# A change to a kernel

A Trainium2 kernel in Tile. Each change is traced through the code before it is run; then its result is given, and at the end why.

## The inputs

From the reference program:

~~~python
kernel_name = 'mk_conv_preact_d4_conv_nchw256_9f6c7f'
~~~

The reference program's inputs, by name, type and shape:

~~~text
x: float32 [4, 256, 64, 64]
L0_conv_conv_w: float32 [256, 256]
L0_conv_bn1_g: float32 [256]
L0_conv_bn1_b: float32 [256]
L0_conv_bn1_m: float32 [256]
L0_conv_bn1_v: float32 [256]
L0_conv_dw_w: float32 [256, 1, 3, 3]
L0_conv_dw_b: float32 [256]
L0_conv_dwbn_g: float32 [256]
L0_conv_dwbn_b: float32 [256]
L0_conv_dwbn_m: float32 [256]
L0_conv_dwbn_v: float32 [256]
L0_conv_off_w: float32 [72, 256]
L0_conv_off_b: float32 [72]
L0_conv_mask_w: float32 [36, 256]
L0_conv_mask_b: float32 [36]
L0_conv_inproj_w: float32 [256, 256]
L0_conv_inproj_b: float32 [256]
L0_conv_outproj_w: float32 [256, 256]
L0_conv_outproj_b: float32 [256]
L0_conv_bn2_g: float32 [256]
L0_conv_bn2_b: float32 [256]
L0_conv_bn2_m: float32 [256]
L0_conv_bn2_v: float32 [256]
L0_conv_se_down_w: float32 [64, 256]
L0_conv_se_down_b: float32 [64]
L0_conv_se_up_w: float32 [256, 64]
L0_conv_se_up_b: float32 [256]
L0_conv_fc1_w: float32 [1024, 256]
L0_conv_fc1_b: float32 [1024]
L0_conv_fc2_w: float32 [256, 1024]
L0_conv_fc2_b: float32 [256]
L1_conv_qkv_w: float32 [768, 256, 1, 1]
L1_conv_qkv_bn_scale: float32 [768]
L1_conv_qkv_bn_bias: float32 [768]
L1_conv_agg_dw_w: float32 [768, 1, 5, 5]
L1_conv_agg_dw_b: float32 [768]
L1_conv_agg_pw_w: float32 [768, 1, 1, 1]
L1_conv_agg_pw_b: float32 [768]
L1_conv_proj_w: float32 [256, 512, 1, 1]
L1_conv_proj_bn_scale: float32 [256]
L1_conv_proj_bn_bias: float32 [256]
L2_conv_weights: float32 [589824, 1]
L3_conv_theta_w: float32 [128, 256]
L3_conv_theta_b: float32 [128]
L3_conv_phi_w: float32 [128, 256]
L3_conv_phi_b: float32 [128]
L3_conv_g_w: float32 [128, 256]
L3_conv_g_b: float32 [128]
L3_conv_wz_w: float32 [256, 128]
L3_conv_wz_b: float32 [256]
~~~

## The kernel

This version passes the check below. Parts that the changes do not touch are left out, as marked.

~~~python
from contextlib import ExitStack
from functools import partial
from itertools import cycle
import concourse.bass as bass
import concourse.tile as tile
from concourse import mybir
from concourse.masks import make_identity
F32 = mybir.dt.float32
I32 = mybir.dt.int32
AF = mybir.ActivationFunctionType
ALU = mybir.AluOpType
AX = mybir.AxisListType
PSUM = bass.MemoryType.PSUM
DRAM = bass.MemoryType.DRAM
P = 128
N, C, H, W = 4, 256, 64, 64
HW = H * W
KT = C // P
NB = HW // 512
NT = HW // P
G, PT = 4, 9
Q = G * PT
CT = 8
NCH = NT // CT
RP, WR, UR, BR = 14, 4, 2, 16
RS, BP = RP * PT, RP * BR
BLOCKS = [(p0, min(BP, HW - p0)) for p0 in range(0, HW, BP)]
OB = 16
TY, TX = H + 2, W + 3
SLOPE = 0.01
CONVOLVE, OFFSETS = NB * 17 + 18, NCH * 60
FEED = NB * 40 + 8
LINEAR = 1130
SECOND = 631
EPS_BN = 1e-5
EPS_GN = 1e-5
EPS_ATT = 1e-5
VEC = {}
# ... lines 39 to 48 left out
NVEC = _at
ROWS = {"inproj_b": (0, C), "offmask_b": (C, 3 * Q), "g_b": (C + 3 * Q, P)}
NROWS = C + 3 * Q + P
CON = {"bd": (0, P), "oh": (P, 16), "bx": (P + 16, Q), "by": (P + 16 + Q, CT * Q),
       "gi": (P + 16 + Q + CT * Q, Q), "sel": (P + 16 + 2 * Q + CT * Q, 4 * P),
       "own": (P + 16 + 2 * Q + CT * Q + 4 * P, OB)}
NCON = P + 16 + 2 * Q + CT * Q + 4 * P + OB
class Net:
    def __init__(self, ctx, tc, a, out):
        self.tc, self.nc, self.a, self.out = tc, tc.nc, a, out
        e = ctx.enter_context
        self.cp = e(tc.tile_pool(name="const", bufs=1, side="left"))
        self.gp = e(tc.tile_pool(name="gather", bufs=2, side="left"))
        self.sp2 = e(tc.tile_pool(name="samp", bufs=2, side="left"))
        self.ps1 = e(tc.tile_pool(name="ps1", bufs=1, space=PSUM))
        self.mm = e(tc.tile_pool(name="mm", bufs=3, space=PSUM))
        self.dp = e(tc.tile_pool(name="scratch", bufs=1, space=DRAM))
    def ps(self, name="ps"):
        return self.mm.tile([P, 512], F32, name=name, tag="mm")
    def rsqrt(self, pool, v, eps, cols, name):
        nc = self.nc
        ve = pool.tile([P, cols], F32, name=name + "_ve")
        nc.vector.tensor_scalar(ve, v, eps, None, ALU.add)
        r = pool.tile([P, cols], F32, name=name + "_r")
        nc.scalar.activation(r, ve, AF.Sqrt)
        nc.vector.reciprocal(r, r)
        t = pool.tile([P, cols], F32, name=name + "_t")
# ... lines 76 to 78 left out
        nc.vector.tensor_tensor(r, r, t, ALU.mult)
        return r
    def stats(self, st, x, b):
        for k in range(KT):
            self.nc.vector.bn_stats(st[:, k, b, :], x[:, k])
    def groupnorm(self, pool, st, name):
        nc = self.nc
        mv = pool.tile([P, KT, 2], F32, name=name + "_mv")
# ... lines 87 to 91 left out
        mg = pool.tile([P, KT], F32, name=name + "_mg")
        nc.vector.tensor_copy(mg, pg[:, 0:KT])
        d = pool.tile([P, KT], F32, name=name + "_d")
        nc.vector.tensor_tensor(d, mv[:, :, 0], mg, ALU.subtract)
        nc.vector.tensor_tensor(d, d, d, ALU.mult)
        nc.vector.tensor_tensor(d, d, mv[:, :, 1], ALU.add)
# ... lines 98 to 101 left out
        bi = pool.tile([P, KT], F32, name=name + "_bi")
        nc.vector.scalar_tensor_tensor(bi, mg, -1.0, sc, ALU.mult, ALU.mult)
        yield 4
        return sc, bi
    def folded(self, pool, out, w, sc, bi, name):
        nc = self.nc
        n = w.shape[2] // P
        ps = self.ps(name + "_pb")
        for m in range(n):
            for k in range(KT):
                nc.tensor.matmul(ps[:, m:m + 1], w[:, k, m * P:(m + 1) * P], bi[:, k:k + 1], start=k == 0, stop=k == KT - 1)
        add = pool.tile([P, n], F32, name=name + "_add")
        nc.vector.tensor_copy(add, ps[:, 0:n])
        for k in range(KT):
            nc.scalar.activation(out[:, k], w[:, k], AF.Identity, scale=sc[:, k:k + 1])
        return add
    def block(self, pool, src, b, name, **more):
        t = pool.tile([P, KT, 512], F32, name=name, **more)
        self.nc.sync.dma_start(t, src[:, :, b * 512:(b + 1) * 512])
        return t
    def vec(self, name, i=0, n=1):
        at = VEC[name][0] + i
        return self.v[:, at:at + n]
    def con(self, name):
        at, n = CON[name]
        return self.cn[:, at:at + n]
    def row(self, name):
        at, n = ROWS[name]
        return self.rows[:, at:at + n]
    def leaky(self, pool, out, ps, bias, low):
        nc = self.nc
        t = pool.tile([P, 512], F32, name="lk")
        nc.scalar.activation(t, ps, AF.Identity, bias=low, scale=SLOPE)
        nc.vector.scalar_tensor_tensor(out, ps, bias, t, ALU.add, ALU.max)
    def depthwise(self, acc, src, w, k, rows, cols, r0, bias=None, step=lambda cost: cost):
        nc = self.nc
        for t in range(k * k):
            s = src[:, r0 + t // k:r0 + t // k + rows, t % k:t % k + cols]
            wt = w[:, t:t + 1]
            if t:
                nc.vector.scalar_tensor_tensor(acc, s, wt, acc, ALU.mult, ALU.add)
            elif bias is not None:
                nc.vector.tensor_scalar(acc, s, wt, bias, ALU.mult, ALU.add)
            else:
                nc.vector.tensor_scalar(acc, s, wt, None, ALU.mult)
            if t % 3 == 2 or t == k * k - 1:
                yield step(3.9)
    def setup(self):
        nc, cp, a = self.nc, self.cp, self.a
        self.v = cp.tile([P, NVEC], F32, name="vec")
        nc.sync.dma_start(self.v, a["vec"])
        self.cn = cp.tile([P, NCON], F32, name="con")
        nc.sync.dma_start(self.cn, a["con"])
        self.rows = cp.tile([P, NROWS], F32, name="rows")
        nc.sync.dma_start(self.rows, a["rows"])
        self.ow = cp.tile([P, G, C], F32, name="ow")
        nc.sync.dma_start(self.ow, a["outproj_wT"])
        self.ident = cp.tile([P, P], F32, name="ident")
        make_identity(nc, self.ident)
        self.ones = cp.tile([P, P], F32, name="ones")
        nc.vector.memset(self.ones, 1.0)
        self.bd8 = cp.tile([P, P], F32, name="bd8")
        nc.vector.tensor_scalar(self.bd8, self.con("bd"), 0.125, None, ALU.mult)
        inv = self.rsqrt(cp, self.vec("bn_v", n=6), EPS_BN, 6, "bn")
        nc.vector.tensor_tensor(inv, inv, self.vec("bn_g", n=6), ALU.mult)
        sh = cp.tile([P, 6], F32, name="bn_sh")
        nc.vector.tensor_scalar(sh, self.vec("bn_m", n=6), -1.0, None, ALU.mult)
        nc.vector.tensor_tensor(sh[:, 2:6], sh[:, 2:6], self.vec("dw_b", n=4), ALU.add)
        nc.vector.tensor_tensor(sh, sh, inv, ALU.mult)
        nc.vector.tensor_tensor(sh, sh, self.vec("bn_b", n=6), ALU.add)
        self.inv, self.sh = inv, sh
        self.w5 = self.vec("dw5", n=150).rearrange("p (m t) -> p m t", t=25)
        nc.vector.tensor_tensor(
            self.w5, self.w5, self.vec("agg_pw_w", n=6).unsqueeze(2).to_broadcast([P, 6, 25]), ALU.mult)
        self.w3 = self.vec("dw3", n=18).rearrange("p (k t) -> p k t", t=9)
        nc.vector.tensor_tensor(self.w3, self.w3, inv[:, 2:4].unsqueeze(2).to_broadcast([P, KT, 9]), ALU.mult)
        self.low1 = cp.tile([P, 8], F32, name="low1")
        nc.vector.tensor_scalar(self.low1, self.vec("fc1_b", n=8), SLOPE, None, ALU.mult)
        self.b5 = cp.tile([P, 6], F32, name="b5")
        nc.vector.tensor_tensor(self.b5, self.vec("agg_dw_b", n=6), self.vec("agg_pw_w", n=6), ALU.mult)
        nc.vector.tensor_tensor(self.b5, self.b5, self.vec("agg_pw_b", n=6), ALU.add)
        self.zero = cp.tile([P, TX * 2], F32, name="zero")
        nc.vector.memset(self.zero, 0.0)
        dt = self.dp.tile
        im = range(N)
        self.tab = [dt([G, TY, TX, 2, 64], F32, name=f"tab{n}") for n in im]
        self.y_d = [dt([P, KT, HW], F32, name=f"y{n}") for n in im]
        self.xy_d, self.x2_d, self.x3_d, self.x4_d, self.x5_d = (
            [dt([P, KT, HW], F32, name=f"x{i}{n}") for n in im] for i in range(1, 6))
        self.s_d = [dt([HW * PT + 2 * RS, G * 5], F32, name=f"sd{n}") for n in im]
        for n in im:
            nc.sync.dma_start(self.s_d[n][HW * PT:].rearrange("(p r) f -> p (r f)", r=2), self.zero[0:RS, 0:G * 10])
        self.w2_d = dt([P, KT, 9, C], F32, name="w2")
    def binarise(self):
        nc = self.nc
        with self.tc.tile_pool(name="bin", bufs=1, side="right") as sp:
            w = sp.tile([P, KT, 9, C], F32, name="w")
            nc.sync.dma_start(w, self.a["w2T"])
            t = sp.tile([P, KT * 9, C], F32, name="t")
            wf = w.rearrange("p k t o -> p (k t) o")
            nc.vector.scalar_tensor_tensor(t, wf, -1.0, wf, ALU.mult, ALU.max)
            ps = self.ps()
            for i in range(KT * 9):
                nc.tensor.matmul(ps[:, 0:C], self.ones, t[:, i, :], start=i == 0, stop=i == KT * 9 - 1)
            scale = sp.tile([P, C], F32, name="scale")
            nc.vector.tensor_scalar(scale, ps[:, 0:C], 1.0 / (C * 9), None, ALU.mult)
            s = sp.tile([P, KT * 9, C], F32, name="s")
            nc.vector.tensor_scalar(t, wf, 0.0, None, ALU.is_lt)
            nc.vector.scalar_tensor_tensor(s, wf, 0.0, t, ALU.is_gt, ALU.subtract)
            nc.vector.tensor_tensor(s, s, scale.unsqueeze(1).to_broadcast([P, KT * 9, C]), ALU.mult)
            nc.vector.tensor_scalar(t, wf, -1.0, 1.0, ALU.max, ALU.min)
            nc.vector.tensor_tensor(s, s, t, ALU.subtract)
            nc.vector.tensor_tensor(s, s, t, ALU.add)
            nc.sync.dma_start(self.w2_d.rearrange("p k t o -> p (k t) o"), s)
    def weights(self, pool):
        nc = self.nc
        w = {}
        for key, name, n in (("cw", "conv_wT", C), ("iw", "inproj_wT", C), ("mw", "offmask_wT", 3 * Q)):
            w[key] = pool.tile([P, KT, n], F32, name=key)
            nc.sync.dma_start(w[key], self.a[name])
        ps = self.ps()
        for m in range(KT):
            dg = pool.tile([P, P], F32, name=f"dg{m}")
            nc.vector.tensor_scalar(dg, self.ident, self.inv[:, m:m + 1], None, ALU.mult)
            nc.tensor.matmul(ps[:, m * P:(m + 1) * P], self.ones, dg, start=True, stop=True)
        for k in range(KT):
            nc.vector.tensor_tensor(w["cw"][:, k], w["cw"][:, k], ps[:, 0:C], ALU.mult)
        return w
    def convolve(self, n, w, sp, bp, pads, used):
        nc, a = self.nc, self.a
        src = a["x"][n].rearrange("(k p) s -> p k s", p=P)
        st = sp.tile([P, KT, NB, 6], F32, name="st")
        for b in range(NB):
            self.stats(st, self.block(bp, src, b, "x", bufs=4), b)
            yield 1.5
        sc, bi = yield from self.groupnorm(sp, st, "g0")
        cw = sp.tile([P, KT, C], F32, name="cwf")
        sh = self.folded(sp, cw, w["cw"], sc, bi, "g0")
        nc.vector.tensor_tensor(sh, sh, self.sh[:, 0:KT], ALU.add)
        low = sp.tile([P, KT], F32, name="low")
        nc.vector.tensor_scalar(low, sh, SLOPE, None, ALU.mult)
        yield 4
        tab, z = self.tab[n], self.zero
# ... lines 245 to 248 left out
            for xx in (0, TX - 2, TX - 1):
                nc.sync.dma_start(tab[g, 1:TY - 2, xx].rearrange("y s c -> y (s c)"), z[0:TY - 3, 0:P])
                nc.sync.dma_start(tab[g, 0, xx:xx + 1, 1, :], z[0:1, 0:64])
                nc.sync.dma_start(tab[g, TY - 2, xx:xx + 1, 0, :], z[0:1, 0:64])
        yield 2
        new = lambda c: self.padded(bp, KT, 18, 1, c, bufs=3)
        own = {0: new(0)}
        rw = lambda v: v.rearrange("p (r w) -> p r w", w=W)
        def convolved(b, x, yb, m):
            ps = self.ps()
            for k in range(KT):
                nc.tensor.matmul(ps, cw[:, k, m * P:(m + 1) * P], x[:, k], start=k == 0, stop=k == KT - 1)
            self.leaky(bp, yb[:, m], ps, sh[:, m:m + 1], low[:, m:m + 1])
            self.spread({c: p[:, m] for c, p in own.items()}, rw(yb[:, m]), b, 1)
        def projected(b, x, yb, xo, j2):
            ps = self.ps().rearrange("p (j o) -> p j o", o=C)
            for j in range(2):
                at = (2 * j2 + j) * P
                for k in range(KT):
                    nc.tensor.matmul(ps[:, j], yb[:, k, at:at + P], w["iw"][:, k], start=k == 0, stop=k == KT - 1)
            nc.vector.tensor_tensor(xo[:, 2 * j2:2 * j2 + 2, :], ps,
                                    self.row("inproj_b").unsqueeze(1).to_broadcast([P, 2, C]), ALU.add)
            nc.vector.scalar_tensor_tensor(x[:, j2], yb[:, j2], self.vec("fc2_b", j2), x[:, j2], ALU.add, ALU.add)
            if not j2:
                return
            nc.sync.dma_start(self.xy_d[n][:, :, b * 512:(b + 1) * 512], x)
            for r in range(2):
                for s in range(2):
                    for j in range(4):
                        yi = 8 * b + 2 * j + r + 1 - s
                        nc.sync.dma_start(
                            tab[:, yi, 1:W + 1, s, :].rearrange("g x c -> x g c"),
                            xo[r * 64:(r + 1) * 64, j, :].rearrange("p (g c) -> p g c", g=G))
        last = None
        for b in range(NB + 1):
            if b < NB:
                c, h = divmod(b, 2)
                if h and c + 1 < NCH:
                    while len(pads) - len(used) > 1:
                        yield 0
                    own[c + 1] = new(c + 1)
                x = self.block(bp, src, b, "x", bufs=4)
                yb = bp.tile([P, KT, 512], F32, name="yc")
            for m in range(KT):
                if b < NB:
                    convolved(b, x, yb, m)
                    if m:
                        nc.sync.dma_start(self.y_d[n][:, :, b * 512:(b + 1) * 512], yb)
                    yield 4
                if last:
                    if not m:
                        xo = bp.tile([P, 4, C], F32, name="xo")
                    projected(*last, xo, m)
                    yield 4
            last = b, x, yb
            if b < NB and b and not h:
                pads.append((n, c - 1, own.pop(c - 1)))
        pads.append((n, NCH - 1, own.pop(NCH - 1)))
    def shifts(self, images, mw, bp, pads, used):
        for i in range(len(images) * NCH):
            while i >= len(pads):
                yield 0
            yield from self.offsets(*pads[i], mw, bp, used)
    def padded(self, pool, k, rows, pad, c, name="pad", **more):
        t = pool.tile([P, k, rows, W + 2 * pad], F32, name=name, **more)
        edges = [t[:, :, :, 0:pad], t[:, :, :, W + pad:]]
        edges += [t[:, :, 0:pad, pad:W + pad]] * (c == 0) + [t[:, :, rows - pad:, pad:W + pad]] * (c == NCH - 1)
        for v in edges:
            self.nc.vector.memset(v, 0.0)
        return t
    def spread(self, pads, v, b, pad, first=None):
        nc = self.nc
        c, h = divmod(b, 2)
        own = pads[c][:, pad + 8 * h:pad + 8 * h + 8, pad:W + pad]
        if first:
            first(own)
        else:
            nc.scalar.copy(own, v)
        if h and c + 1 < NCH:
            nc.scalar.copy(pads[c + 1][:, 0:pad, pad:W + pad], (own if first else v)[:, 8 - pad:8])
        if c and not h:
            nc.scalar.copy(pads[c - 1][:, 16 + pad:, pad:W + pad], (own if first else v)[:, 0:pad])
    def offsets(self, n, c, y, mw, bp, used):
        nc = self.nc
        t = bp.tile([P, KT, 1024], F32, name="t", bufs=1)
        for k in range(KT):
            acc = self.ps1.tile([P, 16, W], F32, name="agg", tag="agg")
            yield from self.depthwise(acc, y[:, k], self.w3[:, k], 3, 16, W, 0, bias=self.sh[:, 2 + k:3 + k])
            yield 2
            nc.scalar.activation(t[:, k], acc.rearrange("p r w -> p (r w)"), AF.Identity, scale=SLOPE)
            yield 2
            nc.vector.tensor_tensor(t[:, k], acc.rearrange("p r w -> p (r w)"), t[:, k], ALU.max)
            yield 3
        used.append(c)
        off = bp.tile([P, CT, 2 * Q], F32, name="off")
        ml = bp.tile([P, CT, Q], F32, name="ml")
        for h in range(2):
            ps = self.ps().rearrange("p (j o) -> p j o", o=P)
            for j in range(4):
                at = (4 * h + j) * P
                for k in range(KT):
                    nc.tensor.matmul(ps[:, j, 0:3 * Q], t[:, k, at:at + P], mw[:, k], start=k == 0, stop=k == KT - 1)
            ob = self.row("offmask_b").unsqueeze(1).to_broadcast([P, 4, 3 * Q])
            nc.vector.tensor_tensor(off[:, 4 * h:4 * h + 4], ps[:, :, 0:2 * Q], ob[:, :, 0:2 * Q], ALU.add)
            nc.vector.tensor_tensor(ml[:, 4 * h:4 * h + 4], ps[:, :, 2 * Q:3 * Q], ob[:, :, 2 * Q:3 * Q], ALU.add)
            yield 3
        yield from self.coordinates(bp, n, c, off, ml)
    def coordinates(self, bp, n, c, off, ml):
        nc = self.nc
        M = CT * Q
        loc = bp.tile([P, 2, M], F32, name="loc")
        o4 = off.rearrange("p t (q d) -> p t q d", d=2)
        tq = lambda v: v.rearrange("p (t q) -> p t q", q=Q)
        nc.vector.tensor_tensor(tq(loc[:, 0]), o4[:, :, :, 0],
                                self.con("bx").unsqueeze(1).to_broadcast([P, CT, Q]), ALU.add)
        nc.vector.scalar_tensor_tensor(tq(loc[:, 1]), o4[:, :, :, 1], float(2 * CT * c), tq(self.con("by")), ALU.add, ALU.add)
        nc.vector.tensor_scalar(loc, loc, -1.0, float(W), ALU.max, ALU.min)
        li = bp.tile([P, 2, M], I32, name="li")
        nc.vector.tensor_copy(li, loc)
        f0 = bp.tile([P, 2, M], F32, name="f0")
        nc.vector.tensor_copy(f0, li)
        gt = bp.tile([P, 2, M], F32, name="gt")
        nc.vector.tensor_tensor(gt, f0, loc, ALU.is_gt)
        nc.vector.tensor_tensor(f0, f0, gt, ALU.subtract)
        nc.vector.tensor_tensor(loc, loc, f0, ALU.subtract)
        w0 = gt
        nc.vector.tensor_scalar(w0, loc, -1.0, 1.0, ALU.mult, ALU.add)
        t1 = bp.tile([P, M], F32, name="t1")
        nc.vector.scalar_tensor_tensor(t1, f0[:, 1], float(TX), f0[:, 0], ALU.mult, ALU.add)
        sd = bp.tile([P, CT, PT, G * 5], F32, name="sd")
        gq = lambda v: v.rearrange("p (t g q) -> p t g q", g=G, q=PT)
        nc.vector.tensor_tensor(
            sd.bitcast(I32)[:, :, :, 0:G].rearrange("p t q g -> p t g q"), gq(t1),
            self.con("gi").rearrange("p (g q) -> p g q", q=PT).unsqueeze(1).to_broadcast([P, CT, G, PT]), ALU.add)
        yield 7
        mg = ml.rearrange("p t (g q) -> p (t g) q", q=PT)
        mx = bp.tile([P, CT * G], F32, name="mx")
        bc = lambda v: v.unsqueeze(2).to_broadcast([P, CT * G, PT])
        nc.vector.tensor_reduce(mx, mg, AX.X, ALU.max)
        nc.vector.tensor_tensor(mg, mg, bc(mx), ALU.subtract)
        nc.scalar.activation(mg, mg, AF.Exp)
        yield 3
        nc.vector.tensor_reduce(mx, mg, AX.X, ALU.add)
        nc.vector.reciprocal(mx, mx)
        nc.vector.tensor_tensor(mg, mg, bc(mx), ALU.mult)
# ... lines 394 to 396 left out
        for xt, wx in ((0, w0[:, 0]), (1, loc[:, 0])):
            ax = bp.tile([P, M], F32, name="ax")
# ... lines 399 to 405 left out
    def sample(self, n, ssum):
        nc, sp = self.nc, self.sp2
        table = self.tab[n].rearrange("g y x s c -> (g y x) (s c)")
        blocks, images, at, dp, dT, po, later = {}, {}, {}, {}, {}, {}, {}
        def halves(name):
            t = self.ps1.tile([P, 2, 256], F32, name=name, tag=name)
            return cycle([t[:, 0], t[:, 1]])
        accs, dps = halves("acc"), halves("dp")
        def load(b):
            p0, np_ = BLOCKS[b]
            whole, part = np_ // RP, np_ % RP
            nr = whole + (part > 0)
            sl = sp.tile([P, BR, G * 5], F32, name="sl")
            rows = self.s_d[n][p0 * PT:p0 * PT + nr * RS, :].rearrange("(r p) f -> p r f", p=RS)
            more = self.s_d[n][p0 * PT + RS:p0 * PT + (nr + 1) * RS, :].rearrange("(r p) f -> p r f", p=RS)
            nc.sync.dma_start(sl[0:RS, 0:nr], rows)
            nc.sync.dma_start(sl[RS:P, 0:nr], more[0:P - RS])
            rounds = [(r, RP) for r in range(whole)] + [(whole, part)] * (part > 0)
            blocks[b] = sl, rounds
        def weigh(b, r):
            sl, rounds = blocks[b]
            nu = min(WR, len(rounds) - r)
            wm = self.gp.tile([P, WR, 4 * G, OB], F32, name="wm")
            sh = [P, nu, 4 * G, OB]
            nc.vector.tensor_tensor(
                wm[:, 0:nu], self.con("own").unsqueeze(1).unsqueeze(1).to_broadcast(sh),
                sl[:, r:r + nu, G:].unsqueeze(3).to_broadcast(sh), ALU.mult)
            return wm
        def gathered(sl, wm, acc, r):
            r4, acc = r % WR, acc[:, r % UR * P:(r % UR + 1) * P]
            g = self.gp.tile([P, G, 256], F32, name="g", bufs=7)
            for i in range(G):
                nc.gpsimd.indirect_dma_start(
                    out=g[:, i, :], out_offset=None, in_=table,
                    in_offset=bass.IndirectOffsetOnAxis(ap=sl.bitcast(I32)[:, r, i:i + 1], axis=0))
            for x in range(2):
                for i in range(G):
                    nc.tensor.matmul(acc[32 * i:32 * i + 32, :], wm[:, r4, 4 * i + 2 * x:4 * i + 2 * x + 2, :],
                                     g[:, i, x * P:(x + 1) * P], start=x == 0, stop=x == 1)
        def moved(acc, nu, u):
            at[u] = sp.tile([P, UR, P], F32, name="at")
            nc.scalar.copy(at[u].rearrange("p v c -> p (v c)")[:, 0:nu * P], acc[:, 0:nu * P])
        def turned(nu, u):
            dp[u] = next(dps).rearrange("p (v g s o) -> p v g s o", v=UR, g=G, s=2)
            for v in range(nu):
                nc.tensor.transpose(dp[u][:, v].rearrange("p g s o -> p (g s o)"), at[u][:, v], self.ident)
        def spread(unit, b, u):
            if b not in dT:
                p0, np_ = BLOCKS[b]
                dT[b] = sp.tile([P, G, BP], F32, name="dT", bufs=1)
                images[b] = sp.tile([P, KT, BP], F32, name="yb")
                nc.sync.dma_start(images[b][:, :, 0:np_], self.y_d[n][:, :, p0:p0 + np_])
            full = sum(1 for _, m in unit if m == RP)
            for v0, v1, m in ((0, full, RP), (full, len(unit), unit[-1][1])):
                for s in range(2):
                    if v0 < v1:
                        hs = slice(64 * s, 64 * s + 64)
                        q0 = RP * (unit[0][0] + v0)
                        nc.scalar.copy(
                            dT[b][hs, :, q0:q0 + m * (v1 - v0)].rearrange("p g (v o) -> p g v o", o=m),
                            dp[u][hs, v0:v1, :, s, 0:m].rearrange("p v g o -> p g v o"))
        def project(b, m):
            np_ = BLOCKS[b][1]
            po[m] = self.ps("po")
            for k in range(G):
                nc.tensor.matmul(po[m][:, 0:np_], self.ow[:, k, m * P:(m + 1) * P], dT[b][:, k, 0:np_], start=k == 0, stop=k == G - 1)
        def add(b, m):
            ym = images[b][:, m, 0:BLOCKS[b][1]]
            nc.vector.tensor_tensor(ym, po[m][:, 0:BLOCKS[b][1]], ym, ALU.add)
        def finish(b, m):
            p0, np_ = BLOCKS[b]
            ym = images[b][:, m, 0:np_]
            nc.scalar.activation(ym, ym, AF.Identity, bias=self.sh[:, 4 + m:5 + m],
                                 scale=self.inv[:, 4 + m:5 + m], accum_out=ssum[:, m, b:b + 1])
            if m == KT - 1:
                nc.sync.dma_start(self.x2_d[n][:, :, p0:p0 + np_], images[b][:, :, 0:np_])
# ... lines 482 to 513 left out
    def feedforward(self, n, ssum, st):
        nc, tc, a = self.nc, self.tc, self.a
        with tc.tile_pool(name=f"fa{n}", bufs=1, side="right") as sp, \
                tc.tile_pool(name=f"fb{n}", bufs=2, side="right") as bp:
            f1 = sp.tile([P, KT, 4 * C], F32, name="f1")
            nc.sync.dma_start(f1, a["fc1_wT"])
            f2 = sp.tile([P, 4 * KT, C], F32, name="f2")
            nc.sync.dma_start(f2, a["fc2_wT"])
            sd = sp.tile([P, KT, 64], F32, name="sd")
            nc.sync.dma_start(sd, a["se_down_wT"])
            su = sp.tile([64, C], F32, name="su")
            nc.sync.dma_start(su, a["se_up_wT"])
            mean = sp.tile([P, KT], F32, name="mean")
# ... lines 527 to 531 left out
            dn = sp.tile([64, 1], F32, name="dn")
            nc.scalar.activation(dn, ps[0:64, 0:1], AF.Relu, bias=self.vec("se_down_b")[0:64])
            yield 2
            ex = sp.tile([P, KT], F32, name="ex")
# ... lines 536 to 542 left out
            for b in range(NB):
                x2 = self.block(bp, self.x2_d[n], b, "x2f")
                xy = self.block(bp, self.xy_d[n], b, "xyf")
                hm = bp.tile([P, 4 * KT, 512], F32, name="hm", bufs=1)
# ... lines 547 to 561 left out
    def layer1(self, n, st, st2):
# ... lines 563 to 565 left out
        with tc.tile_pool(name=f"la{n}", bufs=1, side="right") as sp, \
                tc.tile_pool(name=f"lb{n}", bufs=2, side="right") as bp:
            qw = sp.tile([P, KT, 3 * C], F32, name="qw")
            nc.sync.dma_start(qw, a["qkv_wT"])
            pw = sp.tile([P, 4, C], F32, name="pw")
# ... lines 571 to 576 left out
            ln = sp.tile([P, 4, P], F32, name="ln")
            ld = sp.tile([P, 4, 64], F32, name="ld")
            nc.vector.memset(ld, 0.0)
            later = []
            def step(cost):
                if later:
                    later.pop(0)()
                return cost
            def rows(tiles, seen):
                new = lambda c: [self.padded(bp, 1, 20, 2, c, f"pad{i}", bufs=3) for i in range(2)]
                pads = {0: new(0)}
                for b in range(NB):
# ... lines 589 to 593 left out
                    for i, t in enumerate(tiles):
# ... lines 595 to 599 left out
                        if seen:
                            v = bp.tile([P, 512], F32, name="v", tag=f"v{i}")
# ... lines 602 to 613 left out
            def aggregate(pd, i, name, func, **more):
                acc = self.ps1.tile([P, 16, W], F32, name="agg", tag="agg")
                yield from self.depthwise(acc, pd, self.w5[:, i], 5, 16, W, 0, bias=self.b5[:, i:i + 1], step=step)
                v = bp.tile([P, 16, W], F32, name=name, tag="ag", bufs=3)
                nc.scalar.activation(v, acc, func, **more)
                yield step(2)
                return v
            for t in range(2):
                ks = sp.tile([P, 2, NB], F32, name=f"ks{t}")
                sums = {}
                sums[0] = self.ps1.tile([P, 2, P], F32, name="vk", tag="vk")
                def outer(kind, kv, vv, first, last):
                    at = [slice(i, i + 256) for i in range(0, kv.shape[1], 256)]
                    kts = []
                    def turned(cs):
                        pt = self.ps("pt").rearrange("p (s j c) -> p s j c", s=2, j=2)
                        for j in range(2):
                            nc.tensor.transpose(pt[:, 0, j], kv[:, cs][:, j * P:(j + 1) * P], self.ident)
                            nc.tensor.transpose(pt[:, 1, j], vv[:, cs][:, j * P:(j + 1) * P], self.ident)
                        kts.append(bp.tile([P, 2, 2, P], F32, name="kt", tag="kt", bufs=4))
                        nc.scalar.copy(kts[-1], pt)
                    def added(i):
                        for j in range(2):
                            nc.tensor.matmul(sums[0][:, kind], kts[i][:, 0, j], kts[i][:, 1, j],
                                             start=first and i + j == 0, stop=last and i + 1 == len(at) and j == 1,
                                             skip_group_check=True)
                    def both(i):
                        if i < len(at):
                            turned(at[i])
                        if i:
                            added(i - 1)
# ... lines 645 to 656 left out
                for kind in range(2):
                    j = 2 * kind + t
                    nc.vector.tensor_tensor(ln[:, j], sums[0][:, kind], self.con("bd"), ALU.mult)
                    kk = sp.tile([P, 1], F32, name=f"kk{j}")
                    nc.vector.tensor_reduce(kk, ks[:, kind, 0:(NB, NCH)[kind]], AX.X, ALU.add)
                    nc.vector.tensor_scalar(ld[:, j, 16 * j:16 * j + 16], self.con("oh"), kk, None, ALU.mult)
            def output(c, qp, aq):
                qh = [[q[:, 2 + 8 * h:10 + 8 * h, 2:W + 2] for q in qp] + [v[:, 8 * h:8 * h + 8, :] for v in aq] for h in range(2)]
                rd, xv, ot = [], [], {}
                def dens():
                    pd = self.ps("den")
                    for h in range(2):
                        for j in range(4):
                            nc.tensor.matmul(pd[64 * h:64 * h + 64], ld[:, j], qh[h][j], start=j == 0, stop=j == 3)
                    rd.append(bp.tile([P, 512], F32, name="rd", tag="v1"))
                    nc.vector.tensor_scalar(rd[0], pd, EPS_ATT, None, ALU.add)
                    nc.vector.reciprocal(rd[0], rd[0])
                def head(h, j):
                    if not j:
                        xv.append(self.block(bp, self.x3_d[n], 2 * c + h, "xq", bufs=1))
                    pn = self.ps("num")
                    nc.tensor.matmul(pn, ln[:, j], qh[h][j], start=True, stop=True)
                    hs = slice(64 * h, 64 * h + 64)
                    pb = self.ps("rden")
                    nc.tensor.matmul(pb, self.con("sel")[hs, j * P:(j + 1) * P], rd[0][hs], start=True, stop=True)
                    ot[h, j] = bp.tile([P, 512], F32, name="ot", tag="kt", bufs=4)
                    nc.scalar.copy(ot[h, j], pn)
                    nc.vector.tensor_tensor(ot[h, j], ot[h, j], pb, ALU.mult)
                def proj(h, m):
                    b, x = 2 * c + h, xv[h]
                    ps = self.ps()
                    for j in range(4):
                        nc.tensor.matmul(ps, pw[:, j, m * P:(m + 1) * P], ot[h, j], start=j == 0, stop=j == 3)
                    r = bp.tile([P, 512], F32, name="pr", tag="v0")
                    nc.scalar.activation(r, ps, AF.Relu, bias=self.vec("proj_b", m), scale=self.vec("proj_s", m))
                    nc.vector.tensor_tensor(x[:, m], x[:, m], r, ALU.add)
                    if m == KT - 1:
                        self.stats(st2, x, b)
                        nc.sync.dma_start(self.x4_d[n][:, :, b * 512:(b + 1) * 512], x)
# ... lines 696 to 709 left out
    def layer2(self, n, st, st3):
        nc, tc = self.nc, self.tc
        with tc.tile_pool(name=f"ca{n}", bufs=1, side="left") as sp, \
                tc.tile_pool(name=f"cb{n}", bufs=2, side="left") as bp:
            w = sp.tile([P, KT, 9, C], F32, name="w2")
# ... lines 715 to 717 left out
            for b in range(NB):
                lo, hi = max(8 * b - 1, 0), min(8 * b + 9, H)
                xp = bp.tile([P, KT, 10, W + 2], F32, name="xp")
# ... lines 721 to 723 left out
                for k in range(KT):
                    v = xp[:, k, lo - 8 * b + 1:hi - 8 * b + 1, 1:W + 1]
                    nc.sync.dma_start(v, self.x4_d[n][:, k, lo * W:hi * W].rearrange("p (r w) -> p r w", w=W))
                    nc.scalar.activation(v, v, AF.Identity, bias=bi[:, k:k + 1], scale=sc[:, k:k + 1])
                xv = self.block(bp, self.x4_d[n], b, "x4")
                def leave(m, ps, xv, b):
                    nc.vector.tensor_tensor(xv[:, m], xv[:, m], ps, ALU.add)
                    if m == KT - 1:
                        self.stats(st3, xv, b)
                        nc.sync.dma_start(self.x5_d[n][:, :, b * 512:(b + 1) * 512], xv)
                for m in range(KT):
                    ps = self.ps()
                    for i in range(KT * 9):
# ... lines 737 to 739 left out
                        if i % 3 == 2:
                            if before:
                                before.pop()()
                            yield 2.7
                    before.append(partial(leave, m, ps, xv, b))
            before.pop()()
    def layer3(self, n, st):
        nc, tc, a = self.nc, self.tc, self.a
        M = HW // 4
        with tc.tile_pool(name=f"na{n}", bufs=1, side="left") as sp, \
                tc.tile_pool(name=f"nb{n}", bufs=2, side="left") as bp:
            tw = sp.tile([P, KT, P], F32, name="tw")
            nc.sync.dma_start(tw, a["theta_wT"])
            fw = sp.tile([P, KT, P], F32, name="fw")
            nc.sync.dma_start(fw, a["phi_wT"])
            gw = sp.tile([P, KT, P], F32, name="gw")
            nc.sync.dma_start(gw, a["g_wT"])
            ww = sp.tile([P, C], F32, name="ww")
            nc.sync.dma_start(ww, a["wz_wT"])
            sc, bi = yield from self.groupnorm(sp, st, "g3")
            sc1 = sp.tile([P, KT], F32, name="sc1")
            nc.vector.tensor_scalar(sc1, sc, 1.0, None, ALU.add)
            bi1 = sp.tile([P, KT], F32, name="bi1")
            nc.vector.tensor_tensor(bi1, bi, self.vec("wz_b", n=2), ALU.add)
            bb = sp.tile([P, KT, P], F32, name="bb")
            ps = self.ps()
            for k in range(KT):
                nc.vector.tensor_scalar(bb[:, k], self.ones, bi[:, k:k + 1], None, ALU.mult)
                nc.tensor.matmul(ps[:, 0:P], bb[:, k], gw[:, k], start=k == 0, stop=k == KT - 1)
            gb = sp.tile([P, P], F32, name="gb")
# ... lines 770 to 775 left out
            for k in range(KT):
                nc.scalar.activation(gw[:, k], gw[:, k], AF.Identity, scale=sc[:, k:k + 1])
            th = sp.tile([P, HW], F32, name="th")
            ph = sp.tile([P, M], F32, name="ph")
            gt = sp.tile([P, 8, P], F32, name="gt")
            for b in range(NB):
                x = self.block(bp, self.x5_d[n], b, "x5")
                ps = self.ps()
                for k in range(KT):
                    nc.tensor.matmul(ps, tw[:, k], x[:, k], start=k == 0, stop=k == KT - 1)
                nc.scalar.activation(th[:, b * 512:(b + 1) * 512], ps, AF.Identity, bias=tb)
                m1 = bp.tile([P, KT, 256], F32, name="m1", tag="pe")
                v = x.rearrange("p k (x d) -> p k x d", d=2)
                nc.vector.tensor_tensor(m1, v[:, :, :, 0], v[:, :, :, 1], ALU.max)
                v = m1.rearrange("p k (r d x) -> p k r d x", d=2, x=W // 2)
                xq = bp.tile([P, KT, P], F32, name="xq", tag="m2")
                nc.vector.tensor_tensor(xq.rearrange("p k (r x) -> p k r x", x=W // 2),
                                        v[:, :, :, 0], v[:, :, :, 1], ALU.max)
                yield 4
                ps = self.ps()
                for k in range(KT):
                    nc.tensor.matmul(ps[:, 0:P], fw[:, k], xq[:, k], start=k == 0, stop=k == KT - 1)
                for k in range(KT):
                    nc.tensor.matmul(ps[:, P:2 * P], xq[:, k], gw[:, k], start=k == 0, stop=k == KT - 1)
                nc.scalar.activation(ph[:, b * P:(b + 1) * P], ps[:, 0:P], AF.Identity, bias=fb)
                nc.vector.tensor_tensor(gt[:, b], ps[:, P:2 * P], gb, ALU.add)
                yield 2
            tv = th.rearrange("p (n j) -> p j n", j=NT)
            for b in range(NB):
                m2 = bp.tile([P, 512], F32, name="m2")
                for j in range(4):
                    s = [self.ps("s") for _ in range(2)]
                    mx = bp.tile([P, 3], F32, name="mx3")
                    for i in range(2):
                        nc.tensor.matmul(s[i], tv[:, 4 * b + j], ph[:, i * 512:(i + 1) * 512], start=True, stop=True)
                        nc.vector.tensor_reduce(mx[:, i:i + 1], s[i], AX.X, ALU.max)
                    nc.vector.tensor_scalar(mx[:, 2:3], mx[:, 0:1], mx[:, 1:2], -1.0, ALU.max, ALU.mult)
                    yield 1.5
                    pe = bp.tile([P, M], F32, name="pe")
                    den = bp.tile([P, 3], F32, name="den3")
                    for i in range(2):
                        nc.scalar.activation(pe[:, i * 512:(i + 1) * 512], s[i], AF.Exp, bias=mx[:, 2:3], accum_out=den[:, i:i + 1])
                    yield 2
                    nc.vector.tensor_tensor(den[:, 2:3], den[:, 0:1], den[:, 1:2], ALU.add)
                    nc.vector.reciprocal(den[:, 2:3], den[:, 2:3])
                    pT = bp.tile([P, 8, P], F32, name="pT")
# ... lines 822 to 831 left out
                    yield 3
                r = self.block(bp, self.x5_d[n], b, "x5")
                for k in range(KT):
                    ps = self.ps()
                    nc.tensor.matmul(ps, ww[:, k * P:(k + 1) * P], m2, start=True, stop=True)
                    nc.scalar.activation(r[:, k], r[:, k], AF.Identity, bias=bi1[:, k:k + 1], scale=sc1[:, k:k + 1])
                    nc.vector.tensor_tensor(r[:, k], r[:, k], ps, ALU.add)
                nc.sync.dma_start(self.out[n, :, b * 512:(b + 1) * 512].rearrange("(k p) s -> p k s", p=P), r)
    def run(self):
        self.setup()
        self.binarise()
        tile = lambda name, shape, bufs: self.sp2.tile(shape, F32, name=name, bufs=bufs)
        stats = lambda: {i: tile(f"st{i}", [P, KT, NB, 6], 2) for i in (1, 2, 3)}
        ssum = [tile(f"ssum{n}", [P, KT, len(BLOCKS)], 1) for n in range(N)]
        st = {}
        def feed(n):
            st[n] = stats()
            return self.feedforward(n, ssum[n], st[n][1])
        linear = lambda n: self.layer1(n, st[n][1], st[n][2])
        def second(n):
            yield from self.layer2(n, st[n][2], st[n][3])
            yield from self.layer3(n, st[n][3])
        def beside(steps, number, *works):
            spent, open_ = [0] * len(works), set(range(len(works)))
            def advance(share):
                for j in sorted(open_):
                    work, total, lo, hi = works[j]
                    while j in open_ and lo <= share and spent[j] < total * (share - lo) / (hi - lo) or share >= hi:
                        cost = next(work, None)
                        if cost is None:
                            open_.discard(j)
                        if not cost:
                            break
                        spent[j] += cost
            for i, _ in enumerate(steps, 1):
                advance(i / number)
            while open_:
                advance(float("inf"))
        rounds = sum(-(-n_ // RP) for _, n_ in BLOCKS)
        E = mybir.EngineType
        ordered = lambda: self.tc.manual_schedule(engines={E.PE, E.DVE, E.Activation, E.Pool})
        with self.tc.tile_pool(name="pw", bufs=1, side="right") as wp, \
                self.tc.tile_pool(name="pa", bufs=1, side="right") as sp, \
                self.tc.tile_pool(name="pb", bufs=2, side="right") as bp:
            w = self.weights(wp)
            def prepare(images):
                pads, used = [], []
                n = len(images)
                return [((y for i in images for y in self.convolve(i, w, sp, bp, pads, used)), n * CONVOLVE, 0, 1 - 0.12 / n),
                        (self.shifts(images, w["mw"], bp, pads, used), n * OFFSETS, 0.2 / n, 1)]
            beside(range(64), 64, *prepare([0]))
            with ordered():
                beside(self.sample(0, ssum[0]), rounds, *prepare(list(range(1, N))))
        behind = lambda n: [(feed(n), FEED, 0, 0.2), (linear(n), LINEAR, 0.2, 1)]
        with ordered():
            beside(self.sample(1, ssum[1]), rounds, *behind(0))
            for n in range(2, N):
                beside(self.sample(n, ssum[n]), rounds, *behind(n - 1), (second(n - 2), SECOND, 0.2, 1))
        beside(range(64), 64, *behind(N - 1), (second(N - 2), SECOND, 0.2, 1))
        for _ in second(N - 1):
            pass
def build(tc, a, out):
    with ExitStack() as ctx:
        Net(ctx, tc, a, out).run()
def arrays(x, **w):
    import numpy as np
    l0, l1, l3 = "L0_conv_", "L1_conv_", "L3_conv_"
    asc = np.ascontiguousarray
    def lhsT(m):
        o, i = m.shape
        return asc(m.T.reshape(i // P, P, o).transpose(1, 0, 2))
    def cols(v):
        return v.reshape(-1, P).T
    perm = np.arange(3 * C).reshape(32, 3, 8).transpose(1, 0, 2).ravel()
    bn = ("bn1", "dwbn", "bn2")
# ... lines 907 to 924 left out
    con = {
# ... lines 926 to 929 left out
        "gi": np.broadcast_to((q // PT) * TY * TX + TX + 1, (P, Q)),
        "own": p[:, None] // PT == np.arange(OB)[None],
        "sel": (p[:, None, None] % 64 == 16 * np.arange(4)[None, :, None] + p[None, None] // 8).reshape(P, -1),
    }
    rows = np.concatenate([w[l0 + "inproj_b"], w[l0 + "off_b"], w[l0 + "mask_b"], w[l3 + "g_b"]])
    return {
# ... lines 936 to 942 left out
        "outproj_wT": asc(np.tile(w[l0 + "outproj_w"].T.reshape(G, 64, C).transpose(1, 0, 2), (2, 1, 1))),
# ... lines 944 to 948 left out
        "proj_wT": lhsT(w[l1 + "proj_w"].reshape(C, 2 * C)),
        "w2T": asc(w["L2_conv_weights"].reshape(C, KT, P, 9).transpose(2, 1, 3, 0)),
        "theta_wT": lhsT(w[l3 + "theta_w"]),
        "phi_wT": lhsT(w[l3 + "phi_w"]),
# ... lines 953 to 955 left out
def kernel(**inputs):
    import numpy as np
    import concourse.bacc as bacc
    from concourse.bass_utils import run_bass_kernel_spmd
    sent = arrays(**{k: np.asarray(v) for k, v in inputs.items()})
    nc = bacc.Bacc("TRN2", target_bir_lowering=False, num_devices=1)
    a = {k: nc.dram_tensor(f"in_{k}", v.shape, mybir.dt.from_np(v.dtype), kind="ExternalInput").ap()
         for k, v in sent.items()}
    out = nc.dram_tensor("out", (N, C, HW), F32, kind="ExternalOutput").ap()
    with tile.TileContext(nc) as tc:
        build(tc, a, out)
    r = run_bass_kernel_spmd(nc, [{f"in_{k}": v for k, v in sent.items()}], core_ids=[0])
    return r.results[0]["out"].reshape(N, C, H, W)
~~~

## The check

Each version is built for the chip and then run in the instruction-level simulator with its race detector on. The run must end, and the outputs must be finite and agree with the reference within bounds. A version can fail by a data race, a semaphore race, a deadlock, NaN or inf, wrong values, a read of memory that it has not written, or a refusal by the build. The simulator fills memory that was never written with NaN and refuses most reads of bytes that still belong to an earlier tile. Tile gives a tile its slot at its first write; tiles of one tag take their slots in the order in which the code first writes them, while other ready work may be reordered; a deadlock over slots is found when the kernel is built.

## Change 1, to the kernel above

~~~diff
--- before.py
+++ after.py
@@ -28,7 +28,7 @@
 OB = 16
 TY, TX = H + 2, W + 3
 SLOPE = 0.01
-CONVOLVE, OFFSETS = NB * 17 + 18, NCH * 60
+CONVOLVE, OFFSETS, BINARY = NB * 13 + 18, 60, 56
 FEED = NB * 40 + 8
 LINEAR = 1130
 SECOND = 631
@@ -194,25 +194,42 @@
         self.w2_d = dt([P, KT, 9, C], F32, name="w2")
     def binarise(self):
         nc = self.nc
-        with self.tc.tile_pool(name="bin", bufs=1, side="right") as sp:
-            w = sp.tile([P, KT, 9, C], F32, name="w")
-            nc.sync.dma_start(w, self.a["w2T"])
-            t = sp.tile([P, KT * 9, C], F32, name="t")
-            wf = w.rearrange("p k t o -> p (k t) o")
-            nc.vector.scalar_tensor_tensor(t, wf, -1.0, wf, ALU.mult, ALU.max)
+        parts = [(k, slice(t, t + 3)) for k in range(KT) for t in range(0, 9, 3)]
+        with self.tc.tile_pool(name="bin", bufs=1, side="left") as sp, \
+                self.tc.tile_pool(name="bin2", bufs=2, side="left") as bp:
+            def real(part):
+                k, t = part
+                w = bp.tile([P, 3, C], F32, name="w")
+                nc.sync.dma_start(w, self.a["w2T"][:, k, t])
+                return w
+            sums = sp.tile([P, 6, C], F32, name="sums")
+            for i, part in enumerate(parts):
+                w = real(part)
+                yield 1
+                t = bp.tile([P, 3, C], F32, name="t")
+                nc.vector.scalar_tensor_tensor(t, w, -1.0, w, ALU.mult, ALU.max)
+                nc.vector.tensor_reduce(sums[:, i], t.rearrange("p t o -> p o t"), AX.X, ALU.add)
+                yield 2
             ps = self.ps()
-            for i in range(KT * 9):
-                nc.tensor.matmul(ps[:, 0:C], self.ones, t[:, i, :], start=i == 0, stop=i == KT * 9 - 1)
+            for i in range(6):
+                nc.tensor.matmul(ps[:, 0:C], self.ones, sums[:, i], start=i == 0, stop=i == 5)
             scale = sp.tile([P, C], F32, name="scale")
-            nc.vector.tensor_scalar(scale, ps[:, 0:C], 1.0 / (C * 9), None, ALU.mult)
-            s = sp.tile([P, KT * 9, C], F32, name="s")
-            nc.vector.tensor_scalar(t, wf, 0.0, None, ALU.is_lt)
-            nc.vector.scalar_tensor_tensor(s, wf, 0.0, t, ALU.is_gt, ALU.subtract)
-            nc.vector.tensor_tensor(s, s, scale.unsqueeze(1).to_broadcast([P, KT * 9, C]), ALU.mult)
-            nc.vector.tensor_scalar(t, wf, -1.0, 1.0, ALU.max, ALU.min)
-            nc.vector.tensor_tensor(s, s, t, ALU.subtract)
-            nc.vector.tensor_tensor(s, s, t, ALU.add)
-            nc.sync.dma_start(self.w2_d.rearrange("p k t o -> p (k t) o"), s)
+            nc.scalar.activation(scale, ps[:, 0:C], AF.Copy, scale=1.0 / (C * 9))
+            yield 2
+            for part in parts:
+                w = real(part)
+                yield 1
+                t = bp.tile([P, 3, C], F32, name="t")
+                s = bp.tile([P, 3, C], F32, name="s")
+                nc.vector.tensor_scalar(t, w, 0.0, None, ALU.is_lt)
+                nc.vector.scalar_tensor_tensor(s, w, 0.0, t, ALU.is_gt, ALU.subtract)
+                nc.vector.tensor_tensor(s, s, scale.unsqueeze(1).to_broadcast([P, 3, C]), ALU.mult)
+                yield 3
+                nc.vector.tensor_scalar(t, w, -1.0, 1.0, ALU.max, ALU.min)
+                nc.vector.tensor_tensor(s, s, t, ALU.subtract)
+                nc.vector.tensor_tensor(s, s, t, ALU.add)
+                nc.sync.dma_start(self.w2_d[:, part[0], part[1]], s)
+                yield 3
     def weights(self, pool):
         nc = self.nc
         w = {}
@@ -252,20 +269,33 @@
                 nc.sync.dma_start(tab[g, TY - 2, xx:xx + 1, 0, :], z[0:1, 0:64])
         yield 2
         new = lambda c: self.padded(bp, KT, 18, 1, c, bufs=3)
-        own = {0: new(0)}
         rw = lambda v: v.rearrange("p (r w) -> p r w", w=W)
+        later, now = {}, 0
+        def after(lag, f, *args):
+            later.setdefault(now + lag, []).append(partial(f, *args))
         def convolved(b, x, yb, m):
             ps = self.ps()
             for k in range(KT):
                 nc.tensor.matmul(ps, cw[:, k, m * P:(m + 1) * P], x[:, k], start=k == 0, stop=k == KT - 1)
-            self.leaky(bp, yb[:, m], ps, sh[:, m:m + 1], low[:, m:m + 1])
+            t = bp.tile([P, 512], F32, name="lk")
+            after(1, lambda: nc.scalar.activation(t, ps, AF.Identity, bias=low[:, m:m + 1], scale=SLOPE))
+            after(2, lambda: nc.vector.scalar_tensor_tensor(yb[:, m], ps, sh[:, m:m + 1], t, ALU.add, ALU.max))
+            after(3, spread, b, yb, m)
+        def spread(b, yb, m):
             self.spread({c: p[:, m] for c, p in own.items()}, rw(yb[:, m]), b, 1)
+            if m:
+                nc.sync.dma_start(self.y_d[n][:, :, b * 512:(b + 1) * 512], yb)
+                c, h = divmod(b, 2)
+                for ready in [c - 1] * (b > 0 and not h) + [c] * (b == NB - 1):
+                    pads.append((n, ready, own.pop(ready)))
         def projected(b, x, yb, xo, j2):
             ps = self.ps().rearrange("p (j o) -> p j o", o=C)
             for j in range(2):
                 at = (2 * j2 + j) * P
                 for k in range(KT):
                     nc.tensor.matmul(ps[:, j], yb[:, k, at:at + P], w["iw"][:, k], start=k == 0, stop=k == KT - 1)
+            after(1, added, b, x, yb, xo, j2, ps)
+        def added(b, x, yb, xo, j2, ps):
             nc.vector.tensor_tensor(xo[:, 2 * j2:2 * j2 + 2, :], ps,
                                     self.row("inproj_b").unsqueeze(1).to_broadcast([P, 2, C]), ALU.add)
             nc.vector.scalar_tensor_tensor(x[:, j2], yb[:, j2], self.vec("fc2_b", j2), x[:, j2], ALU.add, ALU.add)
@@ -279,33 +309,36 @@
                         nc.sync.dma_start(
                             tab[:, yi, 1:W + 1, s, :].rearrange("g x c -> x g c"),
                             xo[r * 64:(r + 1) * 64, j, :].rearrange("p (g c) -> p g c", g=G))
-        last = None
-        for b in range(NB + 1):
-            if b < NB:
-                c, h = divmod(b, 2)
-                if h and c + 1 < NCH:
-                    while len(pads) - len(used) > 1:
-                        yield 0
-                    own[c + 1] = new(c + 1)
-                x = self.block(bp, src, b, "x", bufs=4)
-                yb = bp.tile([P, KT, 512], F32, name="yc")
-            for m in range(KT):
+        def steps():
+            last = None
+            for b in range(NB + 2):
                 if b < NB:
-                    convolved(b, x, yb, m)
-                    if m:
-                        nc.sync.dma_start(self.y_d[n][:, :, b * 512:(b + 1) * 512], yb)
-                    yield 4
-                if last:
-                    if not m:
-                        xo = bp.tile([P, 4, C], F32, name="xo")
-                    projected(*last, xo, m)
-                    yield 4
-            last = b, x, yb
-            if b < NB and b and not h:
-                pads.append((n, c - 1, own.pop(c - 1)))
-        pads.append((n, NCH - 1, own.pop(NCH - 1)))
-    def shifts(self, images, mw, bp, pads, used):
-        for i in range(len(images) * NCH):
+                    x = self.block(bp, src, b, "x", bufs=4)
+                    yb = bp.tile([P, KT, 512], F32, name="yc", bufs=3)
+                for m in range(KT):
+                    if b < NB:
+                        if not m and (not b or b % 2 and b // 2 + 1 < NCH):
+                            need[now + 2] = (b + 1) // 2
+                        convolved(b, x, yb, m)
+                    yield 2
+                    if last and last[0] < NB:
+                        if not m:
+                            xo = bp.tile([P, 4, C], F32, name="xo")
+                        projected(*last, xo, m)
+                    yield 2
+                last = b, x, yb
+        own, need = {}, {}
+        for cost in steps():
+            yield cost
+            now += 1
+            if now in need:
+                while len(own) + len(pads) - len(used) > 2:
+                    yield 0
+                own[need[now]] = new(need[now])
+            for f in later.pop(now, ()):
+                f()
+    def shifts(self, first, last, mw, bp, pads, used):
+        for i in range(first, last):
             while i >= len(pads):
                 yield 0
             yield from self.offsets(*pads[i], mw, bp, used)
@@ -839,7 +872,6 @@
                 nc.sync.dma_start(self.out[n, :, b * 512:(b + 1) * 512].rearrange("(k p) s -> p k s", p=P), r)
     def run(self):
         self.setup()
-        self.binarise()
         tile = lambda name, shape, bufs: self.sp2.tile(shape, F32, name=name, bufs=bufs)
         stats = lambda: {i: tile(f"st{i}", [P, KT, NB, 6], 2) for i in (1, 2, 3)}
         ssum = [tile(f"ssum{n}", [P, KT, len(BLOCKS)], 1) for n in range(N)]
@@ -874,17 +906,15 @@
                 self.tc.tile_pool(name="pa", bufs=1, side="right") as sp, \
                 self.tc.tile_pool(name="pb", bufs=2, side="right") as bp:
             w = self.weights(wp)
-            def prepare(images):
-                pads, used = [], []
-                n = len(images)
-                return [((y for i in images for y in self.convolve(i, w, sp, bp, pads, used)), n * CONVOLVE, 0, 1 - 0.12 / n),
-                        (self.shifts(images, w["mw"], bp, pads, used), n * OFFSETS, 0.2 / n, 1)]
-            beside(range(64), 64, *prepare([0]))
+            pads, used = [], []
+            convolved = (y for i in range(1, N) for y in self.convolve(i, w, sp, bp, pads, used))
+            shifted = lambda first, last: (self.shifts(first, last, w["mw"], bp, pads, used), (last - first) * OFFSETS)
+            beside(range(64), 64, (self.convolve(0, w, sp, bp, pads, used), CONVOLVE, 0, 1), (*shifted(0, 1), 0.3, 1))
             with ordered():
-                beside(self.sample(0, ssum[0]), rounds, *prepare(list(range(1, N))))
+                beside(self.sample(0, ssum[0]), rounds, (convolved, (N - 1) * CONVOLVE, 0, 0.96), (*shifted(1, N * NCH), 0, 1))
         behind = lambda n: [(feed(n), FEED, 0, 0.2), (linear(n), LINEAR, 0.2, 1)]
         with ordered():
-            beside(self.sample(1, ssum[1]), rounds, *behind(0))
+            beside(self.sample(1, ssum[1]), rounds, (self.binarise(), BINARY, 0, 0.2), *behind(0))
             for n in range(2, N):
                 beside(self.sample(n, ssum[n]), rounds, *behind(n - 1), (second(n - 2), SECOND, 0.2, 1))
         beside(range(64), 64, *behind(N - 1), (second(N - 2), SECOND, 0.2, 1))
~~~

### Trace

1. Hunks in order.
 - Constants: CONVOLVE is now NB\*13+18, OFFSETS 60 per chunk, BINARY 56. These are pacing numbers only.
 - `binarise` becomes a generator with left-side pools `bin` and `bin2` (tags `w`, `t`, `s`, two slots each; `sums`, `scale` single), one `mm` bank, and writes to `w2_d` in six parts.
 - `convolve`: the activation and max of `convolved`, the new `spread`, and `added`, which reads the bank of `projected`, are delayed through `later`. `yc` gets three slots, pads are made through `need`, and `steps` has NB+2 trips.
 - `shifts` takes a chunk range.
 - `run`: only chunk 0 is shifted before `sample(0)`, and chunks 1 to 15 run beside it. `binarise` runs beside `sample(1)`.

2. `binarise` shapes. `sums[:, i]` is [P, C], and the reduce over `"p t o -> p o t"` gives [P, C]. Parts i = 0..5 write all six columns of `sums` before `for i in range(6)` reads them. Their total is the same sum of |w| over 18 slices, in another order. The scaling moves to ScalarE, which may read PSUM and apply an immediate scale. Each sign part is [P, 3, C], with `scale` broadcast to match. `self.w2_d[:, part[0], part[1]]` covers k = 0, 1 and taps 0-2, 3-5, 6-8, so the whole tensor is written.

3. Is `w2_d` complete before `layer2` reads it? The first `second` is `second(0)` in the n=2 round. The round with `sample(1)` ends with `while open_: advance(float("inf"))`, which drains `binarise`. That writer precedes the reader in code, and Tile tracks the dependence.

4. Space for `binarise`: 6 KiB + 1 KiB + 2\*9 KiB = 25 KiB on the left. `layer2`, on that side beside `layer1`, already takes 18 KiB for w2, about 10 KiB for `xp` and 8 KiB for `x4`. The round with `sample(1)` has no `second`, so the left stack stays nested and smaller than the later rounds need.

5. Delays in `convolve`. Step s runs with `now` = s, and work for s+1 runs before step s+1. `convolved(b, m)` is at s = 4b+2m, its activation at s+1, its max at s+2, its spread at s+3.
 - b=0, m=0: `need[2] = 0` makes pad 0 at 2, and spread runs at 3.
 - b=1: `need[6] = 1`, spread at 7 needs pads 0 and 1, and both are in `own`.
 - b=7: 7//2+1 = 4 is not below NCH = 4, so no new pad. Its m=1 spread at 33 pops chunk 3.
 - b=2, m=1: spread at 13 pops chunk 0 after its tail row is copied for both m. `need[14] = 2` follows with one own pad.

6. Does `projected` read `yb` before it is written? Block b is projected at 4(b+1)+1 = 4b+5. The m=1 max ran at 4b+4, so the code writes first. `added` follows at 4b+6 and 4b+8. For b=7 the last is 36, below the 40 steps, so nothing stays in `later`. The trip b=9 has `last[0]` = 8 and is skipped.

7. Slots. Block b of `yc` is last read at 4b+8, and block b+2 is first written at 4b+10, so two are live of three. `x` of b is stored at 4b+8, as block b+2 loads: within four. `lk` is written at s+1 and read at s+2, one live of two. `xo` has at most one or two live.

8. Pads, three slots: creation waits while `len(own) + len(pads) - len(used) > 2`. In the first round only chunk 0 is shifted. Chunk 3 is requested with own {2}, pads 0 and 1, and needs used = 1: 1+2-1 = 2, so it proceeds. The round ends with pads 1, 2, 3 unused. Image 1 requests its first pad when chunk 1 is already used, 0+4-2 = 2, and proceeds; at its second it sees 1+4-2 = 3 and yields 0 until chunk 2 is used. `shifts` has pads 1 to 3 at hand, so it moves. Readers of a reused pad are already in the code before the new memsets, because `used.append(c)` follows the depthwise loops.

9. Can the three `mm` banks lock under `ordered()`? Convolve holds `ps` of `convolved` from s to s+2 and `ps` of `projected` from s+1 to s+2. At an odd yield two are held, and `offsets` needs a third, released in the same run of code before any yield. That fits three. A `po` held over a yield of `sample` would be a fourth: the `offsets` add on VectorE would stand ahead of the add that frees it. The `sample` lines that order `project` and `add` are left out. One comparison: `layer3` holds two `s` banks over `yield 1.5` beside `sample` and `layer1`, whose `dens` and `proj` need another. That is the same demand in a version that passes, so a `po` kept over yields would have met it. This is evidence, not proof. `binarise` takes its bank and frees it without a yield; what `feedforward` holds is left out.

10. Does `sample(0)` read `s_d[0]` before chunks 1 to 3 write it? Chunk c holds 1024 positions. `shifted(1, 16)` paces 15 chunks of 60 over the whole share, with pads ready: chunk 1 ends near share 0.067, chunk 2 near 0.133, chunk 3 near 0.2. Visible costs of a chunk are 37.4 for the depthwise parts, 6, and 10 or more in `coordinates`, so 60 is plausible. Position 1024 lies in block 4 (896 to 1119), sampled near 4/18.3 = 0.22. Block 3 reads up to position 896. Even two blocks of look-ahead loads block 4 near 0.11, after 0.067, and the first three blocks end at 672, inside chunk 0. Position 2048 is met near 0.49. The look-ahead itself is in left-out lines, but the margin is over two blocks. Tables and `y_d[0]` are complete, since `convolve(0)` drains in the first round.

11. Space for the third `yc`: 4 KiB in `pb`. Printed tiles come to about 190 KiB with both sides, against about 208 KiB usable by the Trainium skill's SBUF page.

12. Weighing: no certain fault appears. The riskiest new access is `load` in `sample(0)` reading `s_d[0]` while `shifts` still writes it, closed by the pacing `(*shifted(1, N * NCH), 0, 1)`. The second is PSUM slot demand, which appears to fit. The forecast is a pass, with a slot deadlock as the leading alternative.

Verdict before the run: it passes the check (chance of passing: 75 in 100).

### Result

The version deadlocked.

~~~text
DeadlockException: Deadlock detected!
Tile sl_3096 (needed by I-3097, InstDMACopy from kernel.py::454) is waiting for a slot of tag 'sl' (without tag= or offset=, a tile's tag is its name) of pool 'samp' (bufs=2); all of that tag's slots are held by sl_1918, sl_2505.
Tile yb_3195 (needed by I-3196, InstDMACopy from kernel.py::490) is waiting for a slot of tag 'yb' (without tag= or offset=, a tile's tag is its name) of pool 'samp' (bufs=2); all of that tag's slots are held by yb_2096, yb_2608.
Tile x_3380 (needed by I-3381, InstDMACopy from kernel.py::120) is waiting for a slot of tag 'x' (without tag= or offset=, a tile's tag is its name) of pool 'pb' (bufs=4); all of that tag's slots are held by x_1961, x_2212, x_2675, x_2727.
Tile dT_2607 (needed by I-2610, InstTensorCopy from kernel.py::497) is waiting for a slot of tag 'dT' (without tag= or offset=, a tile's tag is its name) of pool 'samp' (bufs=1); all of that tag's slots are held by dT_2095.
Tile ps_2590 (needed by I-2591, InstMatmult from kernel.py::383) is waiting for a slot of tag 'mm' of pool 'mm' (bufs=3); all of that tag's slots are held by po_2560, ps_2215, ps_2256.
Tile g_2945 (needed by I-2948, InstDMACopy from kernel.py::471) is waiting for a slot of tag 'g' (without tag= or offset=, a tile's tag is its name) of pool 'gather' (bufs=7); all of that tag's slots are held by g_2614, g_2759, g_2803, g_2826, g_2855, g_2883, g_2917.
If the tiles on a line above must be live at the same time, raise bufs= for their tag or give some of them another tag.
  line 995, in kernel: with tile.TileContext(nc) as tc:
~~~

## Trying a fix

Step 9 found this demand: po_2560 is the fourth bank beside convolve's ps_2215 and ps_2256, while offsets needs ps_2590. Its layer3 comparison does not remove it. `after(2, ...)` overlaps convolve's two banks, and the pad wait, placed before `later` runs, prolongs that; convolve may hold one.

~~~diff
--- before.py
+++ after.py
@@ -280,5 +280,5 @@
             t = bp.tile([P, 512], F32, name="lk")
             after(1, lambda: nc.scalar.activation(t, ps, AF.Identity, bias=low[:, m:m + 1], scale=SLOPE))
-            after(2, lambda: nc.vector.scalar_tensor_tensor(yb[:, m], ps, sh[:, m:m + 1], t, ALU.add, ALU.max))
+            after(1, lambda: nc.vector.scalar_tensor_tensor(yb[:, m], ps, sh[:, m:m + 1], t, ALU.add, ALU.max))
             after(3, spread, b, yb, m)
         def spread(b, yb, m):
@@ -332,10 +332,10 @@
             yield cost
             now += 1
+            for f in later.pop(now, ()):
+                f()
             if now in need:
                 while len(own) + len(pads) - len(used) > 2:
                     yield 0
                 own[need[now]] = new(need[now])
-            for f in later.pop(now, ()):
-                f()
     def shifts(self, first, last, mw, bp, pads, used):
         for i in range(first, last):
~~~

The max now frees the bank of convolved before projected takes one, and added frees that before the next convolved. Convolve keeps at most one bank over a yield and none in the pad wait, so offsets and one po fit in three. Pads still precede their spread by one step, and no tile is added. Left-out sample lines could keep two po banks, or another deadlock could be hidden; a pass is more likely. Chance of passing: 77 in 100.

The patched version passed the check.

The run confirms that the two edits together cure the deadlock for the check; the patched version was not run on a chip. Neither edit was tested alone. That convolve may hold one bank rests on left-out `sample` lines, so it is likely rather than shown. The patch gives up one step of delay between a convolution's matmul and its max; the later spread, `added` and the pads stay delayed.

## Why change 1 failed

Under `ordered()` the named engines each keep the order of the code. A lock arises when every read that could free a slot stands, on its engine, behind work that waits for the new tile. If the tiles of tag `mm` live at once in code order, over all interleaved generators, fit `bufs=3`, that tag cannot lock. A larger count need not lock, but does where the engines' orders close such a cycle. Here the message has `po_2560`, `ps_2215` and `ps_2256` holding the three slots while `offsets` waits for `ps_2590`. The VectorE adds of `offsets` read that tile and stand ahead of convolve's delayed max and bias add, and, as inferred with the `sample` lines left out, ahead of the `add` that reads `po`. Before the change, `self.leaky` and the bias add read each convolution bank before the yield, so convolve carried none across it.

On a chip. The build stops while the instructions are being ordered, so no program exists and nothing reaches a chip.

The trace in hindsight. Step 9 went wrong in its weighing. It counted the demand and then set a held `po` aside as "the same demand in a version that passes", comparing `layer3`. Those `s` banks are taken by another generator, with its own order of yields and other neighbours, so the comparison showed nothing about convolve, `offsets` and `sample` together.

The printed code already gave a warning: `project` only fills `po[m]`, while `add` is a separate function that reads it. That made a `po` held over a yield likely, though the lines that order the two are left out.

Step 8 followed the pad wait by its pad counts, and neither it nor step 9 noted that banks of convolve stay held through that wait.

Step 7's slot counts and step 10's pacing were not what failed, and the patched version passed with that pacing unchanged.

To carry over. When a change delays the reader of a PSUM tile past a yield under a fixed schedule, count that tag's slots over every interleaved generator at once, including tiles handed from one step to a later one, such as `po`.
